# A change to a kernel

A Trainium2 kernel in raw Bass. Each change is traced through the code before it is run; then its result is given, and at the end why.

## The inputs

From the reference program:

~~~python
kernel_name = 'mk_prb_d1_jaxref_r8_53a8ca'
_drawn_inputs = setup_inputs
def setup_inputs(seed: int=0):
    np.random.seed(seed)
    _w = jnp.asarray
    def _L0_attn_setup():
        import math
        import jax, jax.numpy as jnp
        import numpy as np
        B, T, C, H = (1, 512, 128, 16)
        HD = C // H
        def get_slopes(n):
            def pow2(n):
                start = 2 ** (-2 ** (-(math.log2(n) - 3)))
                return [start * start ** i for i in range(n)]
            if math.log2(n).is_integer():
                return pow2(n)
            cp2 = 2 ** math.floor(math.log2(n))
            return pow2(cp2) + get_slopes(2 * cp2)[0::2][:n - cp2]
        key = jax.random.key(seed)
        ks = jax.random.split(key, 5)
        x = jax.random.normal(ks[0], (B, T, C), dtype=jnp.float32)
        mk = lambda k: 0.02 * jax.random.normal(k, (C, C), dtype=jnp.float32)
        return {'x': x, 'Wq': mk(ks[1]), 'bq': jnp.zeros((C,), jnp.float32), 'Wk': mk(ks[2]), 'bk': jnp.zeros((C,), jnp.float32), 'Wv': mk(ks[3]), 'bv': jnp.zeros((C,), jnp.float32), 'Wo': 0.02 / math.sqrt(24) * jax.random.normal(ks[4], (C, C), dtype=jnp.float32), 'bo': jnp.zeros((C,), jnp.float32)}
    _L0_attn_in = _L0_attn_setup()
    def _L0_ffn_setup():
        import jax, jax.numpy as jnp
        import numpy as np
        D_MODEL = 128
        HIDDEN = 512
        NUM_EXPERTS = 8
        TOP_K = 2
        DEPTH = 12
        DEPTH_SCALE = 1.0 / np.sqrt(DEPTH)
        key = jax.random.key(seed)
        k_x, k_r, k_g, k_u, k_d = jax.random.split(key, 5)
        s_in = 1.0 / np.sqrt(D_MODEL)
        s_hid = 1.0 / np.sqrt(HIDDEN)
        return {'x': jax.random.normal(k_x, (2, 256, D_MODEL), dtype=jnp.float32), 'Wr': jax.random.normal(k_r, (D_MODEL, NUM_EXPERTS), dtype=jnp.float32) * s_in, 'Wg': jax.random.normal(k_g, (NUM_EXPERTS, D_MODEL, HIDDEN), dtype=jnp.float32) * s_in, 'Wu': jax.random.normal(k_u, (NUM_EXPERTS, D_MODEL, HIDDEN), dtype=jnp.float32) * s_in, 'Wd': jax.random.normal(k_d, (NUM_EXPERTS, HIDDEN, D_MODEL), dtype=jnp.float32) * s_hid}
    _L0_ffn_in = _L0_ffn_setup()
    _d = {'L0_attn_x': _L0_attn_in['x'], 'L0_attn_Wq': _L0_attn_in['Wq'], 'L0_attn_bq': _L0_attn_in['bq'], 'L0_attn_Wk': _L0_attn_in['Wk'], 'L0_attn_bk': _L0_attn_in['bk'], 'L0_attn_Wv': _L0_attn_in['Wv'], 'L0_attn_bv': _L0_attn_in['bv'], 'L0_attn_Wo': _L0_attn_in['Wo'], 'L0_attn_bo': _L0_attn_in['bo'], 'L0_ffn_Wr': _L0_ffn_in['Wr'], 'L0_ffn_Wg': _L0_ffn_in['Wg'], 'L0_ffn_Wu': _L0_ffn_in['Wu'], 'L0_ffn_Wd': _L0_ffn_in['Wd']}
    _x0 = _d['L0_attn_x']
    _d['L0_attn_x'] = jax.random.normal(jax.random.fold_in(jax.random.key(seed), 1), (4, 1024, 128), dtype=_x0.dtype)
    del _x0
    return _d
def setup_inputs(seed=0):
    import zlib
    import numpy as np
    out = dict(_drawn_inputs(seed))
    spreads = {'L0_attn_bq': (0.0, 0.8),
     'L0_attn_bk': (0.0, 0.8),
     'L0_attn_bv': (0.0, 0.8),
     'L0_attn_bo': (0.0, 0.1)}
    factors = {'L0_attn_Wq': 8.0, 'L0_attn_Wk': 8.0, 'L0_attn_Wv': 8.0, 'L0_attn_Wo': 8.0}
    for name, (base, spread) in spreads.items():
        noise = np.random.default_rng([zlib.crc32(name.encode()), seed]).standard_normal(out[name].shape)
        drawn = base * np.exp(spread * noise) if base else spread * noise
        out[name] = jnp.asarray(drawn.astype(out[name].dtype))
    for name, factor in factors.items():
        out[name] = (out[name] * factor).astype(out[name].dtype)
    return out
~~~

## The kernel

This version passes the check below. Parts that the changes do not touch are left out, as marked.

~~~python
import numpy as np
import concourse.bass as bass
from concourse import mybir
from contextlib import ExitStack
fp32 = mybir.dt.float32
bf16 = mybir.dt.bfloat16
i32 = mybir.dt.int32
u32 = mybir.dt.uint32
u16 = mybir.dt.uint16
ALU = mybir.AluOpType
ACT = mybir.ActivationFunctionType
AX = mybir.AxisListType
P = 128
B, T, C = 4, 1024, 128
H, HD = 16, 8
N = B * T
NT = N // P
BT = T // P
HG = 4
NHG = H // HG
G = B * NHG
HALF = T // 2
QT = HALF // P
PARTS = 3
SPLIT = PARTS * PARTS * HD
ROW_ONE = SPLIT
ROW_ZERO = ROW_ONE + PARTS
ROW_MAX = 99
ROWS = ROW_MAX + PARTS
STEP = 5
STEPS = (P - 1) // STEP
ROWS_DIAG = ROWS + STEPS
E, TOPK, HID = 8, 2, 512
HC = HID // P
SLOT_TILES = N * TOPK // P + E
ROW = C + 2
PAD = 8
NEG = -3.0e38
EPS = 1e-5
DEPTH_SCALE = 1.0 / np.sqrt(12)
UNITS = 12
SEQ0 = UNITS * HG + 1
SEQ = UNITS * HG + 2
class Count:
    def __init__(self, c, i=None, a=0):
        self.c, self.i, self.a = c, i, a
    def __add__(self, k):
        return Count(self.c + k, self.i, self.a)
    def __mul__(self, k):
        return Count(self.c * k, self.i, self.a * k)
    def __floordiv__(self, k):
        assert self.a % k == 0
        return Count(self.c // k, self.i, self.a // k)
    def __mod__(self, k):
        assert self.a % k == 0
        return self.c % k
    def v(self):
        return self.c if self.i is None else self.i * self.a + self.c
def max_unit(u):
    if u < 4:
        return u, 0, P * (u + 1), True
    if u < 8:
        return u, 0, HALF, False
    return u - 4, 1, P * (u - 7), True
def prob_unit(u):
    if u < 4:
        return 0, u, P * u, True
    if u < 8:
        return 1, u - 4, 0, False
    return 1, u - 4, P * (u - 8), True
def truncated_parts(a):
    parts, rest = [], a.astype(np.float32)
    for _ in range(PARTS):
        bits = rest.view(np.uint32) & np.uint32(0xFFFF0000)
        parts.append((bits >> 16).astype(np.uint16))
        rest = rest - bits.view(np.float32)
    return parts
def constants(nc):
# ... lines 79 to 83 left out
    alibi = np.tile(parts, (B, 1, 1, 1))
# ... lines 85 to 94 left out
    before = np.where(i[:, None] < i[None, :], 0x3F80, 0).astype(np.uint16)
# ... lines 96 to 100 left out
def build(nc, x, Wq, bq, Wk, bk, Wv, bv, Wo, bo, Wr, Wg, Wu, Wd, out):
    alibi, eye, causal, before, fixed_q, fixed_k = [t.ap() for t in constants(nc)]
    q_split = nc.dram_tensor("q_split", [G, HG, (2 * PARTS - 1) * HD, T], bf16).ap()
    k_split = nc.dram_tensor("k_split", [G, HG, PARTS * HD, T], bf16).ap()
    slots = nc.dram_tensor("slots", [SLOT_TILES * P, ROW], fp32).ap()
    routed = nc.dram_tensor("routed", [N * TOPK + PAD * P, C], fp32).ap()
    ctx = ExitStack()
    with ctx:
        def sb(name, shape, dt=fp32):
            return ctx.enter_context(nc.sbuf_tensor(name, shape, dt))
        def sem(name):
            return ctx.enter_context(nc.semaphore(name))
        def sems(name, n=2):
            return [sem(f"{name}{i}") for i in range(n)]
        ps = ctx.enter_context(nc.psum_tensor("ps", [P, 8, HALF], fp32))
# ... lines 116 to 129 left out
        split = [a.bitcast(bf16).rearrange("p (s i t) -> p s i t", s=2, i=PARTS)
                 for a in (weights[:, 9 * T:12 * T], prob_sb[:, 0:3 * T])]
# ... lines 132 to 146 left out
        stat = sb("stat", [P, 5, BT])
        mx = sb("mx", [P, 2, HG * QT])
        mx_late = sb("mx_late", [P, HG * QT])
        mx_all = sb("mx_all", [P, HG * QT])
        mt = [sb(f"mt{i}", [HG * QT, PARTS, P], bf16) for i in range(2)]
        mrest = sb("mrest", [HG * QT, P])
        rden = sb("rden", [P, 2, HG * QT])
# ... lines 154 to 160 left out
        meta = sb("meta", [P, NT, TOPK, 3])
        tile_no = sb("tile_no", [1, SLOT_TILES])
        owner = sb("owner", [1, SLOT_TILES * E])
        owner_f = sb("owner_f", [1, SLOT_TILES])
        owner_i = sb("owner_i", [1, SLOT_TILES], i32)
        stage = [sb(f"stage{i}", [P, ROW]) for i in range(2)]
        stage_idx = [sb(f"stage_idx{i}", [P, 1], u32) for i in range(2)]
        padrow = sb("padrow", [P, PAD, ROW])
        row_in = [sb(f"row_in{i}", [P, ROW]) for i in range(4)]
        row_t = [sb(f"row_t{i}", [P, P]) for i in range(2)]
# ... lines 171 to 179 left out
        fin = [prob_sb[:, (4 + i) * HALF:(5 + i) * HALF] for i in range(2)]
        s_const, s_bias, s_fixed, s_ones, s_pad, s_padded, s_iota = [sem("s_" + n) for n in (
            "const", "bias", "fixed", "ones", "pad", "padded", "iota")]
        s_x, s_rest, s_part2, s_part3, s_split = [sems("s_" + n) for n in ("x", "rest", "part2", "part3", "split")]
        s_xc, s_sq, s_var, s_std, s_ln, s_xn, s_xt_ps, s_xt, s_qk_ps, s_qk, s_v_ps, s_v, s_lg_ps, s_lg = [
            sem("s_" + n) for n in ("xc", "sq", "var", "std", "ln", "xn", "xt_ps", "xt", "qk_ps", "qk", "v_ps", "v",
                                    "lg_ps", "lg")]
# ... lines 187 to 189 left out
        s_chunk = sem("s_chunk")
        s_read = sem("s_read")
        s_mx = sem("s_mx")
        s_mpart = sem("s_mpart")
# ... lines 194 to 211 left out
        s_routed = sems("s_routed")
        s_yres = sems("s_yres")
        s_acc, s_fin = sem("s_acc"), sem("s_fin")
        s_out = sems("s_out")
        block = ctx.enter_context(nc.Block())
        CONST = 12 * 16
        GROUP_LOAD = 7 * 16
        def wait_apart(eng, waited, count):
            eng.wait_ge(waited, count.v())
            if count.i is not None:
                eng.nop(nofuse=True)
        def loop_of_groups(eng, step, last):
            with eng.Fori(0, last // 2) as i:
                for k in range(2):
                    step(Count(1 + k, i, 2))
        def loop_of_slots(eng, step):
            for s in range(4):
                step(Count(s))
            with eng.Fori(0, SLOT_TILES // 4 - 2) as i:
                for k in range(4):
                    step(Count(4 + k, i, 4))
            for s in range(SLOT_TILES - 4, SLOT_TILES):
                step(Count(s))
        def turn0(g):
            return g * SEQ + SEQ0
        def chunk_turn(u, h):
            return HG * u + h + (u >= 1) + (u >= 5)
        MT1_TURN, MT0_TURN = HG, 5 * HG + 1
        @block.sync
        def _(sp):
            for b in range(2):
                sp.dma_start(xb[b].rearrange("p (j c) -> p j c", c=C),
                             x[b].rearrange("(j p) c -> p j c", p=P)).then_inc(s_x[b], 16)
            for dst, src in ((ident[:, :], eye), (wq_sb[:, :], Wq), (wk_sb[:, :], Wk), (wv_sb[:, :], Wv),
                             (wo_sb[:, :], Wo), (wr_sb[:, :], Wr), (before_sb[:, :].bitcast(u16), before),
                             (causal_sb[:, :], causal),
                             (bias_qk[:, 0:1], bq.rearrange("(c a) -> c a", a=1)),
                             (bias_qk[:, 1:2], bk.rearrange("(c a) -> c a", a=1)),
                             (bv_row[:, :], bv.rearrange("(a c) -> a c", a=1).to_broadcast([P, C])),
                             (bo_row[:, :], bo.rearrange("(a c) -> a c", a=1).to_broadcast([P, C]))):
                sp.dma_start(dst, src).then_inc(s_const, 16)
            def next_tokens(b):
                sp.wait_ge(s_xc, b - 1)
                sp.dma_start(xb[b % 2].rearrange("p (j c) -> p j c", c=C),
                             x[b].rearrange("(j p) c -> p j c", p=P)).then_inc(s_x[b % 2], 16)
            sp.wait_ge(s_pad, 2)
            for i in range(SLOT_TILES // PAD):
                sp.dma_start(slots[i * PAD * P:(i + 1) * PAD * P, :].rearrange("(j p) c -> p j c", p=P),
                             padrow[:, :, :]).then_inc(s_padded, 16)
            for stacks, fixed in ((qs, fixed_q), (ks, fixed_k)):
                for par in range(2):
                    sp.dma_start(stacks[par][ROW_ONE:ROWS_DIAG, :, :, :].rearrange("r f h t -> r (f h t)")
                                 .rearrange("r (m t) -> r m t", t=P).bitcast(u16),
                                 fixed.unsqueeze(1).to_broadcast([ROWS_DIAG - ROW_ONE, 2 * HG * QT, P])
                                 ).then_inc(s_fixed, 16)
            for b in range(B):
                if b + 2 < B:
                    next_tokens(b + 2)
                for s, dst in enumerate((q_split, k_split)):
                    sp.wait_ge(s_part3[s], b + 1)
                    mine = dst[b * NHG:(b + 1) * NHG].rearrange("g h r t -> (g h) r t")
                    for k in range(2 * PARTS - 1 if s == 0 else PARTS):
                        sp.dma_start(mine[:, k * HD:(k + 1) * HD, :],
                                     split[b % 2][:, s, k % PARTS, :]).then_inc(s_split[b % 2], 16)
            for i in range(2):
                sp.wait_ge(s_split[i], 8 * 16 * (B // 2))
            def load(g, hf):
                par = g % 2
                gi = g.v()
                lo = hf * HALF
                done = s_load[par][hf]
                for i in range(PARTS):
                    rows = slice(i * PARTS * HD, (i + 1) * PARTS * HD)
                    sp.dma_start(qs[par][rows, hf, :, :],
                                 q_split[bass.ds(gi, 1), :, i * HD:(i + PARTS) * HD, lo:lo + HALF]
                                 .rearrange("g h r t -> r (g h) t")).then_inc(done, 16)
                    sp.dma_start(ks[par][rows, hf, :, :],
                                 k_split[bass.ds(gi, 1), :, :, lo:lo + HALF]
                                 .rearrange("g h r t -> r (g h) t")).then_inc(done, 16)
                sp.dma_start(ks[par][ROW_ONE:ROW_ZERO, hf, :, :].bitcast(u16),
                             alibi[bass.ds(gi, 1), :, :, lo:lo + HALF]
                             .rearrange("g i h t -> i (g h) t")).then_inc(done, 16)
            def place_maxima(g, hf):
                sp.wait_ge(s_mt, (g * 2 + (hf + 1)).v())
                for i in range(PARTS):
                    dst = qs[g % 2][ROW_MAX + i:ROW_MAX + i + 1, hf, :, :].rearrange("p h t -> p (h t)")
                    sp.dma_start(dst.rearrange("p (m t) -> p m t", t=P), mt[hf][:, i, :]).then_inc(s_mrow[hf], 16)
            sp.wait_ge(s_fixed, 4 * 16)
            for g in range(2):
                for hf in range(2):
                    load(Count(g), hf)
            place_maxima(Count(0), 0)
            def expert_weights(g):
                e = (g + -1).v()
                at = e * HID
                sp.dma_start(wg_sb[:, bass.ds(at, HID)],
                             Wg[bass.ds(e, 1)].rearrange("e c h -> c (e h)")).then_inc(s_weights, 16)
                sp.dma_start(wu_sb[:, bass.ds(at, HID)],
                             Wu[bass.ds(e, 1)].rearrange("e c h -> c (e h)")).then_inc(s_weights, 16)
                sp.dma_start(wd_sb[:, bass.ds(at, HID)].rearrange("p (j c) -> p j c", c=C),
                             Wd[bass.ds(e, 1)].rearrange("e (j p) c -> p (e j) c", p=P)).then_inc(s_weights, 16)
            def step(g, loads=True, maxima=True, weights=False):
                place_maxima(g, 1)
                if maxima:
                    place_maxima(g + 1, 0)
                if weights:
                    expert_weights(g)
                if loads:
                    sp.wait_ge(s_score, (g * 24 + 16).v())
                    load(g + 2, 0)
                    sp.wait_ge(s_score, (g * 24 + 24).v())
                    load(g + 2, 1)
            step(Count(0))
            sp.wait_ge(s_lg_ps, B)
            with sp.Fori(0, E // 2) as i:
                for k in range(2):
                    step(Count(1 + k, i, 2), weights=True)
            with sp.Fori(E // 2, (G - 4) // 2) as i:
# ... lines 330 to 335 left out
            for b in range(B):
                sp.dma_start(xres[:, b * T:(b + 1) * T].rearrange("p (j c) -> p j c", c=C),
                             x[b].rearrange("(j p) c -> p j c", p=P)).then_inc(s_xres, 16)
            sp.wait_ge(s_padded, 16 * (SLOT_TILES // PAD))
            for r in range(TOPK):
                sp.wait_ge(s_scatter[r], 16 * NT)
            def rows(s):
                if s.a or s.c >= 4:
                    sp.wait_ge(s_y, (s + -3).v())
                    sp.wait_ge(s_yidx, (s + -3).v())
                at = s.v() * P if s.a == 0 else s.i * (s.a * P) + s.c * P
                sp.dma_start(row_in[s % 4][:, :], slots[bass.ds(at, P), :]).then_inc(s_row[s % 4], 16)
            for s in range(4):
                rows(Count(s))
            with sp.Fori(1, SLOT_TILES // 4) as i:
                for k in range(4):
                    rows(Count(k, i, 4))
            for r in range(TOPK):
                sp.wait_ge(s_routed[r], 16 * (SLOT_TILES // 2))
            for n in range(NT // QT):
                if n >= 2:
# ... lines 357 to 361 left out
        def _(pool):
            nc.gpsimd.memset(padrow[:, :, :], 0.0).then_inc(s_pad, 1)
            pool.wait_ge(s_pad, 1)
            nc.gpsimd.iota(padrow[:, :, C + 1], pattern=[[P, PAD]], base=N * TOPK, channel_multiplier=1,
                           allow_small_or_imprecise_dtypes=True).then_inc(s_pad, 1)
            nc.gpsimd.memset(ones_bf[:, :], 1.0).then_inc(s_ones, 1)
            for i in range(2):
                nc.gpsimd.memset(vs[i][:, :, :, :], 0.0).then_inc(s_ones, 1)
            pool.wait_ge(s_ones, 3)
            for i in range(2):
                nc.gpsimd.memset(vs[i][:, :, :, HD:HD + 1], 1.0).then_inc(s_ones, 1)
            nc.gpsimd.iota(eidx[:, :], pattern=[[0, NT], [1, E]], base=0, channel_multiplier=0,
                           allow_small_or_imprecise_dtypes=True).then_inc(s_iota, 1)
            nc.gpsimd.iota(tile_no[:, :], pattern=[[1, SLOT_TILES]], base=0, channel_multiplier=0,
                           allow_small_or_imprecise_dtypes=True).then_inc(s_iota, 1)
            nc.gpsimd.iota(meta[:, :, :, 1], pattern=[[TOPK * P, NT], [1, TOPK]], base=0, channel_multiplier=TOPK,
                           allow_small_or_imprecise_dtypes=True).then_inc(s_iota, 1)
            for b in range(B):
                parts = split[b % 2][:, 1]
                pool.wait_ge(s_qk, 4 * b + 4)
                if b:
                    pool.wait_ge(s_part3[1], b)
                nc.gpsimd.tensor_tensor(rest[1], full[1], parts[:, 0, :], ALU.subtract).then_inc(s_rest[1], 1)
                pool.wait_ge(s_rest[1], b + 1)
                nc.gpsimd.tensor_copy(parts[:, 1, :], rest[1]).then_inc(s_part2[1], 1)
                pool.wait_ge(s_part2[1], b + 1)
                nc.gpsimd.tensor_tensor(parts[:, 2, :], rest[1], parts[:, 1, :], ALU.subtract).then_inc(s_part3[1], 1)
            def copy_values(g):
                gi = g.v()
                at = gi * (BT * HG * HD)
                nc.gpsimd.tensor_copy(vs[g % 2][:, :, :, 0:HD].rearrange("p j c d -> p (j c) d"),
                                      vall[:, bass.ds(at, BT * HG * HD)].rearrange("p (m d) -> p m d", d=HD)
                                      ).then_inc(s_vcopy, 1)
            pool.wait_ge(s_v, 2 * B)
            copy_values(Count(0))
            pool.wait_ge(s_meta, 1)
            pool.wait_ge(s_padded, 16 * (SLOT_TILES // PAD))
            def scatter(g, k, r):
                n = g * 2 + k
                gi = g.v()
                if g.a or n.c >= 1:
                    wait_apart(pool, s_scatter[r], n * 16)
                nc.gpsimd.tensor_copy(stage[r][:, 0:C], xn[:, bass.ds(gi * (2 * C) + k * C, C)]).then_inc(s_staged, 1)
                mine = meta[:, bass.ds(gi * 2 + k, 1), r, :].rearrange("p a m -> p (a m)")
                nc.gpsimd.tensor_copy(stage[r][:, C:ROW], mine[:, 0:2]).then_inc(s_staged, 1)
                nc.gpsimd.tensor_copy(stage_idx[r][:, :], mine[:, 2:3]).then_inc(s_staged, 1)
                wait_apart(pool, s_staged, n * 6 + (3 * r + 3))
                pool.indirect_dma_start(slots[:, :], bass.IndirectOffsetOnAxis(ap=stage_idx[r][:, :], axis=0),
                                        stage[r][:, :], None).then_inc(s_scatter[r], 16)
            def step(g, values=True):
                if values:
                    if g.a or g.c:
                        wait_apart(pool, s_pv, g * UNITS)
                    copy_values(g + 1)
                diagonal = 0
                for u in range(UNITS):
                    if prob_unit(u)[3]:
                        diagonal += 1
                        wait_apart(pool, s_exp, g * 24 + (2 * u + 2))
                        first = prob[u % 2][:, :, 0:P]
                        nc.gpsimd.affine_select(out=first, in_=first, compare_op=ALU.is_ge, fill=0.0, base=0,
                                                pattern=[[0, HG], [1, P]], channel_multiplier=-1).then_inc(s_causal, 1)
                    elif u == 4:
                        for k in range(2):
                            for r in range(TOPK):
                                scatter(g, k, r)
# ... lines 428 to 430 left out
            def put(s):
                pool.wait_ge(s_yidx, (s + 1).v())
                wait_apart(pool, s_y, s + 1)
                pool.indirect_dma_start(routed[:, :], bass.IndirectOffsetOnAxis(ap=y_idx[s % 4][:, :], axis=0),
                                        y_out[s % 2][:, :], None).then_inc(s_routed[s % 2], 16)
            loop_of_slots(pool, put)
        @block.scalar
        def _(act):
            act.wait_ge(s_const, CONST)
            nc.scalar.mul(bias_q_scaled[:, :], bias_qk[:, 0:1], HD ** -0.5).then_inc(s_bias, 1)
            act.wait_ge(s_bias, 1)
            def norm(b):
                act.wait_ge(s_xc, b + 1)
                if b:
                    act.wait_ge(s_var, b)
                nc.scalar.activation(sq, xn[:, b * T:(b + 1) * T], ACT.Square).then_inc(s_sq, 1)
                act.wait_ge(s_var, b + 1)
                if b:
                    act.wait_ge(s_xn, b)
                nc.scalar.activation(stat[:, 2, :], stat[:, 1, :], ACT.Sqrt).then_inc(s_std, 1)
            norm(0)
            for b in range(B):
                for i in range(2):
                    act.wait_ge(s_xt_ps, 2 * b + i + 1)
                    if b >= 2 and i == 0:
                        act.wait_ge(s_lg_ps, b - 1)
                    nc.scalar.copy(xt[b % 2][:, i * HALF:(i + 1) * HALF], ps[:, i, :]).then_inc(s_xt, 1)
                if b + 1 < B:
                    norm(b + 1)
                for s in range(2):
                    act.wait_ge(s_qk_ps, 2 * b + s + 1)
                    if b:
                        act.wait_ge(s_part2[s], b)
                    if b >= 2:
                        act.wait_ge(s_split[b % 2], 8 * 16 * (b // 2))
                    src = ps[:, 2 + 2 * s:4 + 2 * s, :].rearrange("p a t -> p (a t)")
                    bias, scale = (bias_q_scaled[:, :], HD ** -0.5) if s == 0 else (bias_qk[:, 1:2], 1.0)
                    for dst in (full[s], split[b % 2][:, s, 0, :]):
                        nc.scalar.activation(dst, src, ACT.Identity, bias=bias, scale=scale).then_inc(s_qk, 1)
            act.wait_ge(s_gap, 1)
            nc.scalar.activation(rs[:, 4, :], rs[:, 3, :], ACT.Exp).then_inc(s_gap_exp, 1)
            act.wait_ge(s_split[1], 8 * 16 * (B // 2))
            def take_out(g, hf):
                act.wait_ge(s_pv, (g * UNITS + (4 if hf == 0 else UNITS)).v())
                nc.scalar.copy(ot[hf][:, :], ps[:, 6 + hf, :]).then_inc(s_ocopy, 1)
            def step(g):
                for u in range(UNITS):
                    q0 = prob_unit(u)[2]
                    n = HALF - q0
                    if g.a or g.c or u >= 2:
                        act.wait_ge(s_pv, (g * UNITS + (u - 1)).v())
                    for pair in range(2):
                        act.wait_ge(s_score, (g * 24 + (2 * u + pair + 1)).v())
                        nc.scalar.activation(prob[u % 2][:, 2 * pair:2 * pair + 2, 0:n],
                                             ps[:, 2 * pair:2 * pair + 2, 0:n], ACT.Exp).then_inc(s_exp, 1)
                    if u == 0 and (g.a or g.c):
                        take_out(g + -1, 1)
                    if u == 4:
                        take_out(g, 0)
            step(Count(0))
            loop_of_groups(act, step, G - 2)
            step(Count(G - 1))
            take_out(Count(G - 1), 1)
            def copy_row(s):
                act.wait_ge(s_row_ps, (s + 1).v())
                nc.scalar.copy(row_t[s % 2][:, :], ps[:, 4 + s % 2, 0:P]).then_inc(s_row_t, 1)
            copy_row(Count(0))
            copy_row(Count(1))
            act.wait_ge(s_pv, UNITS * G)
            for n in range(NT // QT):
                act.wait_ge(s_at_ps, n + 1)
# ... lines 502 to 504 left out
            def silu(s):
                act.wait_ge(s_gate_ps, (s + 1).v())
                if s.a or s.c >= 2:
                    act.wait_ge(s_hid, (s + -1).v())
                nc.scalar.activation(gate[s % 2][:, :], ps[:, s % 2, :], ACT.Silu).then_inc(s_gate, 1)
            def weigh(s):
                act.wait_ge(s_y_ps, (s + 1).v())
                if s.a or s.c >= 2:
                    act.wait_ge(s_routed[s % 2], (s // 2 * 16).v())
                nc.scalar.activation(y_out[s % 2][:, :], ps[:, 6 + s % 2, 0:C], ACT.Copy,
                                     scale=row_in[s % 4][:, C:C + 1]).then_inc(s_y, 1)
            act.wait_ge(s_res, NT // QT)
            silu(Count(0))
            def expert(s):
                peeled = not s.a
                if not peeled or s.c + 1 < SLOT_TILES:
                    silu(s + 1)
                if not peeled or s.c + 2 < SLOT_TILES:
                    copy_row(s + 2)
                weigh(s)
# ... lines 525 to 533 left out
        def _(dve):
            chain = [0]
            def link(ins):
                chain[0] += 1
                ins.then_inc(s_ln, 1)
                dve.wait_ge(s_ln, chain[0])
            inv, var, std, r, t = [stat[:, i, :] for i in range(5)]
            def col(a):
                return a.unsqueeze(2).to_broadcast([P, BT, C])
            def tiles(a):
                return a.rearrange("p (j c) -> p j c", c=C)
            def norm(b):
                dve.wait_ge(s_x[b % 2], 16 * (b // 2 + 1))
                link(nc.vector.tensor_reduce(inv, tiles(xb[b % 2]), AX.X, ALU.add))
                link(nc.vector.tensor_scalar(t, inv, 1.0 / C, None, ALU.mult))
                mine = tiles(xn[:, b * T:(b + 1) * T])
                nc.vector.tensor_tensor(mine, tiles(xb[b % 2]), col(t), ALU.subtract).then_inc(s_xc, 1)
                dve.wait_ge(s_sq, b + 1)
                link(nc.vector.tensor_reduce(inv, tiles(sq), AX.X, ALU.add))
# ... lines 553 to 559 left out
                link(nc.vector.tensor_tensor(t, t, r, ALU.mult))
                nc.vector.tensor_tensor(mine, mine, col(t), ALU.mult).then_inc(s_xn, 1)
            def split_queries(b):
                parts = split[b % 2][:, 0]
                dve.wait_ge(s_qk, 4 * b + 2)
                nc.vector.tensor_tensor(rest[0], full[0], parts[:, 0, :], ALU.subtract).then_inc(s_rest[0], 1)
                dve.wait_ge(s_rest[0], b + 1)
                nc.vector.tensor_copy(parts[:, 1, :], rest[0]).then_inc(s_part2[0], 1)
                dve.wait_ge(s_part2[0], b + 1)
                nc.vector.tensor_tensor(parts[:, 2, :], rest[0], parts[:, 1, :], ALU.subtract).then_inc(s_part3[0], 1)
            def values(b):
                dve.wait_ge(s_v_ps, b + 1)
                dst = vall[:, b * T:(b + 1) * T].rearrange("p (g j c) -> p j g c", g=NHG, j=BT)
                for i in range(2):
                    for j in range(4):
                        last = nc.vector.tensor_tensor(
                            dst[:, 4 * i + j],
                            ps[:, 6 + i, j * P:(j + 1) * P].rearrange("p (g c) -> p g c", g=NHG),
                            bv_row[:, :].rearrange("p (g c) -> p g c", g=NHG), ALU.add)
                    last.then_inc(s_v, 1)
                dve.wait_ge(s_lg_ps, b + 1)
                nc.vector.tensor_copy(logits[:, b * BT * E:(b + 1) * BT * E], ps[:, 0, 0:BT * E]).then_inc(s_lg, 1)
# ... lines 582 to 588 left out
            def by_token(a):
                return a.rearrange("p (n e) -> p n e", e=E)
            def over_e(a):
                return a.unsqueeze(2).to_broadcast([P, NT, E])
# ... lines 593 to 597 left out
            def top(values, best, pick):
                link(nc.vector.tensor_reduce(best, values, AX.X, ALU.max))
                link(nc.vector.tensor_tensor(hit, values, over_e(best), ALU.is_equal))
                link(nc.vector.scalar_tensor_tensor(work, hit, -float(E), ei, ALU.mult, ALU.add))
                link(nc.vector.tensor_reduce(idx, work, AX.X, ALU.min))
                link(nc.vector.tensor_scalar(idx, idx, float(E), None, ALU.add))
                link(nc.vector.tensor_tensor(pick, ei, over_e(idx), ALU.is_equal))
# ... lines 605 to 634 left out
            link(nc.vector.tensor_tensor(pos, by_token(counts),
                                         ex[:, 4, :].unsqueeze(1).to_broadcast([P, NT, E]), ALU.add))
            for k, pick in enumerate((pick1, pick2)):
                link(nc.vector.tensor_tensor(work, pick, pos, ALU.mult))
                last = nc.vector.tensor_reduce(meta[:, :, k, 2], work, AX.X, ALU.add)
# ... lines 640 to 642 left out
            own = owner[:, :].rearrange("p (n e) -> p n e", e=E)
            link(nc.vector.tensor_tensor(own, ex[0:1, 2, :].unsqueeze(1).to_broadcast([1, SLOT_TILES, E]),
                                         tile_no[:, :].unsqueeze(2).to_broadcast([1, SLOT_TILES, E]), ALU.is_le))
            link(nc.vector.tensor_reduce(owner_f[:, :], own, AX.X, ALU.add))
            nc.vector.tensor_scalar(owner_i[:, :], owner_f[:, :], float(E - 1), None, ALU.min).then_inc(s_owner, 1)
            def read_chunk(g, turn, u, h):
                qt, kh, n, diagonal = max_unit(u)
                dst = mx_late[:, :] if kh else mx[:, qt // QT, :]
                dst = dst[:, h * QT + qt % QT:h * QT + qt % QT + 1]
                src = ps[:, 4 + turn % 2, 0:n]
                if diagonal:
                    wait_apart(dve, s_chunk, turn + 1)
                else:
                    dve.wait_ge(s_chunk, (turn + 1).v())
                if diagonal:
                    ins = nc.vector.tensor_tensor_reduce(out=junk[turn % 2][:, 0:n], in0=src, in1=causal_sb[:, HALF - n:HALF],
                                                         scale=1.0, scalar=NEG, op0=ALU.add, op1=ALU.max,
                                                         accum_out=dst)
                else:
                    ins = nc.vector.tensor_reduce(dst, src, AX.X, ALU.max)
                ins.then_inc(s_read, 1)
            def join_maxima(g, turn):
                dve.wait_ge(s_read, turn.v())
                nc.vector.tensor_tensor(mx_all[:, :], mx[:, 1, :], mx_late[:, :], ALU.max).then_inc(s_mx, 1)
            def split_maxima(g, hf, turn):
                event = g * 2 + hf
                dve.wait_ge(s_chunk, (turn + 1).v())
                if g.a or g.c:
                    dve.wait_ge(s_mrow[hf], (g * (PARTS * 16)).v())
                src = ps[0:HG * QT, 4 + turn % 2, 0:P]
                dst = mt[hf]
                nc.vector.tensor_scalar(dst[:, 0, :], src, -1.0, None, ALU.mult).then_inc(s_mpart, 1)
                dve.wait_ge(s_mpart, (event * 2 + 1).v())
                nc.vector.scalar_tensor_tensor(mrest[:, :], src, -1.0, dst[:, 0, :], ALU.mult,
                                               ALU.subtract).then_inc(s_read, 1)
                dve.wait_ge(s_read, (turn + 1).v())
                nc.vector.tensor_copy(dst[:, 1, :], mrest[:, :]).then_inc(s_mpart, 1)
                dve.wait_ge(s_mpart, (event * 2 + 2).v())
                nc.vector.tensor_tensor(dst[:, 2, :], mrest[:, :], dst[:, 1, :], ALU.subtract).then_inc(s_mt, 1)
            def divide(g, hf):
                dve.wait_ge(s_ot, (g * 2 + (hf + 1)).v())
                src = ps[:, 6 + hf, :].rearrange("p (m w) -> p m w", w=32)
                nc.vector.reciprocal(rden[:, hf, :], src[:, :, HD]).then_inc(s_rden, 1)
                dve.wait_ge(s_rden, (g * 2 + (hf + 1)).v())
                at = g.v() * (BT * HG * HD) + hf * P
                nc.vector.tensor_tensor(attn[:, bass.ds(at, P)].rearrange("p (m d) -> p m d", d=HD),
                                        src[:, :, 0:HD],
                                        rden[:, hf, :].unsqueeze(2).to_broadcast([P, HG * QT, HD]),
                                        ALU.mult).then_inc(s_norm, 1)
            for u in range(UNITS):
                for h in range(HG):
                    read_chunk(Count(0), Count(HG * u + h), u, h)
            join_maxima(Count(0), Count(UNITS * HG))
            split_maxima(Count(0), 0, Count(UNITS * HG))
            def step(g, ahead=True):
                turn = turn0(g)
                for u in range(UNITS):
                    if ahead:
                        for h in range(HG):
                            read_chunk(g + 1, turn + chunk_turn(u, h), u, h)
                    if u == 0:
                        split_maxima(g, 1, turn + (MT1_TURN if ahead else 0))
                    if u == 2 and (g.a or g.c):
                        divide(g + -1, 1)
                    if u == 4 and ahead:
                        split_maxima(g + 1, 0, turn + MT0_TURN)
                    if u == 6:
                        divide(g, 0)
                if ahead:
                    join_maxima(g + 1, turn + SEQ)
            def copy_weights(s):
                if s.a or s.c >= 2:
                    dve.wait_ge(s_up_ps, (s + -1).v())
                e = dve.value_load(owner_i[0:1, bass.ds(s.v(), 1)], min_val=0, max_val=E - 1)
                both = weights[:, 0:2 * E * HID].rearrange("p (w x) -> p w x", w=2)
                nc.vector.tensor_copy(wgu[s % 2].rearrange("p (w x) -> p w x", w=2),
                                      both[:, :, bass.ds(e * HID, HID)]).then_inc(s_wgu, 1)
            step(Count(0))
            loop_of_groups(dve, step, G - 2)
            step(Count(G - 1), ahead=False)
            dve.wait_ge(s_xres, B * 16)
# ... lines 724 to 735 left out
            def gather_heads(n):
                b, hf = divmod(n, 2)
                if n >= 2:
                    dve.wait_ge(s_at_ps, n - 1)
                src = attn[:, b * T:(b + 1) * T].rearrange("p (g j c) -> p j g c", g=NHG, j=BT)
                dst = heads[n % 2][:, :].rearrange("p (j g c) -> p j g c", j=QT, g=NHG)
                nc.vector.tensor_copy(dst, src[:, hf * QT:(hf + 1) * QT]).then_inc(s_heads, 1)
            gather_heads(0)
            gather_heads(1)
# ... lines 745 to 750 left out
            def multiply(s):
                dve.wait_ge(s_gate, (s + 1).v())
                dve.wait_ge(s_up_ps, (s + 1).v())
                if s.a or s.c >= 2:
                    dve.wait_ge(s_y_ps, (s + -1).v())
                nc.vector.tensor_tensor(hid[s % 2][:, :], ps[:, 2 + s % 2, :], gate[s % 2][:, :],
                                        ALU.mult).then_inc(s_hid, 1)
            def expert(s):
                peeled = not s.a
                multiply(s)
                if not peeled or s.c + 2 < SLOT_TILES:
                    copy_weights(s + 2)
                dve.wait_ge(s_row[s % 4], (s // 4 * 16 + 16).v())
                if not peeled or s.c >= 4:
                    dve.wait_ge(s_routed[s % 2], (s // 2 * 16 + -16).v())
                nc.vector.tensor_copy(y_idx[s % 4][:, :], row_in[s % 4][:, C + 1:C + 2]).then_inc(s_yidx, 1)
            loop_of_slots(dve, expert)
            for n in range(NT // QT):
                dve.wait_ge(s_yres[n % 2], 16 * (n // 2 + 1))
                y = yres[n % 2].rearrange("p (j r c) -> p j r c", r=TOPK, c=C)
                mine = tiles(xn[:, n * HALF:(n + 1) * HALF])
                nc.vector.tensor_tensor(mine, mine, y[:, :, 0, :], ALU.add).then_inc(s_acc, 1)
                dve.wait_ge(s_acc, n + 1)
                if n >= 2:
                    dve.wait_ge(s_out[n % 2], 16 * (n // 2))
                nc.vector.tensor_tensor(tiles(fin[n % 2]), mine, y[:, :, 1, :], ALU.add).then_inc(s_fin, 1)
        @block.tensor
        def _(pe):
            pe.wait_ge(s_const, CONST)
            for b in range(B):
# ... lines 781 to 789 left out
                pe.wait_ge(s_xt, 2 * b + 2)
                for s, w in enumerate((wq_sb, wk_sb)):
                    if b:
                        pe.wait_ge(s_qk, 4 * (b - 1) + 2 * s + 2)
                    for i in range(2):
                        last = nc.tensor.matmul(ps[:, 2 + 2 * s + i, :], w[:, :],
# ... lines 796 to 810 left out
            nc.tensor.matmul(ps[:, 1, 0:NT * E], ones_bf[:, :], mask_bf[:, :], start=True, stop=True
                             ).then_inc(s_count, 1)
            def chunk(g, turn, u, h):
                qt, kh, n, _ = max_unit(u)
                if turn.a or turn.c >= 2:
                    pe.wait_ge(s_read, (turn + -1).v())
                nc.tensor.matmul(ps[:, 4 + turn % 2, 0:n],
                                 qs[g % 2][0:ROW_MAX, qt // QT, h, (qt % QT) * P:(qt % QT + 1) * P],
                                 ks[g % 2][0:ROW_MAX, kh, h, 0:n], start=True, stop=True).then_inc(s_chunk, 1)
            def wait_stacks(g, u):
                if u in (0, 4):
                    pe.wait_ge(s_load[g % 2][u // 4], (g // 2 * GROUP_LOAD + GROUP_LOAD).v())
            def transpose_maxima(src, turn):
                pe.wait_ge(s_read, (turn + -1).v())
                nc.tensor.transpose(ps[0:HG * QT, 4 + turn % 2, 0:P], src, ident[:, :]).then_inc(s_chunk, 1)
            def scores(g, u, pair):
                hf, kt, q0, diagonal = prob_unit(u)
                if pair == 0 and u in (0, 4):
                    pe.wait_ge(s_mrow[u // 4], (g * (PARTS * 16) + PARTS * 16).v())
                if g.a or g.c or u:
                    pe.wait_ge(s_exp, (g * 24 + (2 * u + pair - 1)).v())
                pieces = [(ROWS_DIAG, q0, q0 + P)] * diagonal + [(ROWS, q0 + P * diagonal, HALF)]
                for h in (2 * pair, 2 * pair + 1):
                    for rows, lo, hi in pieces:
                        if lo < hi:
                            last = nc.tensor.matmul(ps[:, h, lo - q0:hi - q0],
                                                    ks[g % 2][0:rows, kt // QT, h, (kt % QT) * P:(kt % QT + 1) * P],
                                                    qs[g % 2][0:rows, hf, h, lo:hi], start=True, stop=True)
                last.then_inc(s_score, 1)
            def products(g, u, piece):
                hf, kt, q0, diagonal = prob_unit(u)
                lo = q0 + piece * 2 * P
                hi = min(lo + 2 * P, HALF)
                if lo >= HALF:
                    return
                if piece == 0:
                    if diagonal:
                        pe.wait_ge(s_causal, (g * 8 + (u + 1 if u < 4 else u - 3)).v())
                    else:
                        pe.wait_ge(s_exp, (g * 24 + (2 * u + 2)).v())
                    if u == 0:
                        pe.wait_ge(s_vcopy, (g + 1).v())
                    if u in (0, 4) and (g.a or g.c):
                        pe.wait_ge(s_norm, (g * 2 + (-1 if u == 0 else 0)).v())
                for h in range(HG):
                    last = nc.tensor.matmul(ps[32 * h:32 * h + 32, 6 + hf, lo:hi], vs[g % 2][:, kt, h, :],
                                            prob[u % 2][:, h, lo - q0:hi - q0],
                                            start=(kt == 0 and piece == 0),
                                            stop=(kt == (QT - 1 if hf == 0 else BT - 1)))
                if hi == HALF:
                    last.then_inc(s_pv, 1)
            def transpose_result(g, hf):
                pe.wait_ge(s_ocopy, (g * 2 + (hf + 1)).v())
                for j in range(QT):
                    last = nc.tensor.transpose(ps[:, 6 + hf, j * P:(j + 1) * P], ot[hf][:, j * P:(j + 1) * P],
                                               ident[:, :])
                last.then_inc(s_ot, 1)
            pe.wait_ge(s_ones, 5)
            pe.wait_ge(s_fixed, 4 * 16)
            for u in range(UNITS):
                wait_stacks(Count(0), u)
                for h in range(HG):
                    chunk(Count(0), Count(HG * u + h), u, h)
            pe.wait_ge(s_read, 4 * HG)
            transpose_maxima(mx[:, 0, :], Count(UNITS * HG))
            pe.wait_ge(s_meta, 1)
            for pair in range(2):
                scores(Count(0), 0, pair)
            def step(g, ahead=True):
                turn = turn0(g)
                for u in range(UNITS):
                    if ahead:
                        wait_stacks(g + 1, u)
                    for pair in range(2):
                        if ahead:
                            chunk(g + 1, turn + chunk_turn(u, pair), u, pair)
                        if u + 1 < UNITS:
                            scores(g, u + 1, pair)
                        elif ahead:
                            scores(g + 1, 0, pair)
                    for piece in range(2):
                        if ahead:
                            chunk(g + 1, turn + chunk_turn(u, 2 + piece), u, 2 + piece)
                        products(g, u, piece)
                    if u == 0:
                        pe.wait_ge(s_mx, (g + 1).v())
                        transpose_maxima(mx_all[:, :], turn + (MT1_TURN if ahead else 0))
                    if u == 2 and (g.a or g.c):
                        transpose_result(g + -1, 1)
                    if u == 4 and ahead:
                        pe.wait_ge(s_read, (turn + (chunk_turn(3, HG - 1) + 1)).v())
                        transpose_maxima(mx[:, 0, :], turn + MT0_TURN)
                    if u == 6:
                        transpose_result(g, 0)
# ... lines 905 to 908 left out
            def expert_of(s):
                return pe.value_load(owner_i[0:1, bass.ds(s.v(), 1)], min_val=0, max_val=E - 1)
            def transpose_row(s):
                pe.wait_ge(s_row[s % 4], (s // 4 * 16 + 16).v())
                if s.a or s.c >= 2:
                    pe.wait_ge(s_row_t, (s + -1).v())
                nc.tensor.transpose(ps[:, 4 + s % 2, 0:P], row_in[s % 4][:, 0:C], ident[:, :]).then_inc(s_row_ps, 1)
# ... lines 916 to 918 left out
            def transpose_heads(n):
                if n >= 2:
                    pe.wait_ge(s_at, n - 1)
                pe.wait_ge(s_heads, n + 1)
                for j in range(QT):
                    last = nc.tensor.transpose(ps[:, n % 2, j * P:(j + 1) * P], heads[n % 2][:, j * P:(j + 1) * P],
                                               ident[:, :])
                last.then_inc(s_at_ps, 1)
# ... lines 927 to 941 left out
            def gate_up(s):
                pe.wait_ge(s_wgu, (s + 1).v())
                pe.wait_ge(s_row_t, (s + 1).v())
                if s.a or s.c >= 2:
                    pe.wait_ge(s_hid, (s + -1).v())
                for w, done in enumerate((s_gate_ps, s_up_ps)):
                    for j in range(HC):
                        at = w * HID + j * P
                        last = nc.tensor.matmul(ps[:, 2 * w + s % 2, j * P:(j + 1) * P], wgu[s % 2][:, at:at + P],
                                                row_t[s % 2][:, :], start=True, stop=True)
                    last.then_inc(done, 1)
            def down(s):
                e = expert_of(s)
                pe.wait_ge(s_hid, (s + 1).v())
                if s.a or s.c >= 2:
                    pe.wait_ge(s_y, (s + -1).v())
                for j in range(HC):
                    last = nc.tensor.matmul(ps[:, 6 + s % 2, 0:C], hid[s % 2][:, j * P:(j + 1) * P],
                                            wd_sb[:, bass.ds(e * HID + j * C, C)], start=(j == 0), stop=(j == HC - 1))
                last.then_inc(s_y_ps, 1)
            gate_up(Count(0))
            def expert(s):
                peeled = not s.a
                if not peeled or s.c + 1 < SLOT_TILES:
                    gate_up(s + 1)
                if not peeled or s.c + 2 < SLOT_TILES:
                    transpose_row(s + 2)
                down(s)
            loop_of_slots(pe, expert)
_INS = ['L0_attn_x', 'L0_attn_Wq', 'L0_attn_bq', 'L0_attn_Wk', 'L0_attn_bk', 'L0_attn_Wv', 'L0_attn_bv',
        'L0_attn_Wo', 'L0_attn_bo', 'L0_ffn_Wr', 'L0_ffn_Wg', 'L0_ffn_Wu', 'L0_ffn_Wd']
def kernel(**inputs):
# ... lines 974 to 979 left out
    for name in _INS:
        a = _np.ascontiguousarray(inputs[name])
        arrays[f"in_{name}"] = a
        args.append(nc.dram_tensor(f"in_{name}", a.shape, _mybir.dt.from_np(a.dtype), kind="ExternalInput").ap())
    out = nc.dram_tensor("out_0", (B, T, C), _mybir.dt.float32, kind="ExternalOutput").ap()
# ... lines 985 to 988 left out
~~~

## The check

Each version is built for the chip and then run in the instruction-level simulator with its race detector on. The run must end, and the outputs must be finite and agree with the reference within bounds. A version can fail by a data race, a semaphore race, a deadlock, NaN or inf, wrong values, a read of memory that it has not written, or a refusal by the build. The simulator fills memory that was never written with NaN and refuses most reads of bytes that still belong to an earlier tile. The race detector takes semaphore waits and drains, with what follows from them, as order. Queue order serves between TensorE's matmuls and transposes, except in the row-tile case below; on another engine it does not order a compute instruction's write after an earlier compute instruction's read, whatever the distance. It also counts as data races, when nothing orders them, two engines on one PSUM bank and 32-partition quadrant, reads included; two matmuls from different row tiles of one tiling mode into one bank and quadrant; and two Pool instructions in which different Q7 cores both read or both write the same 16 partitions, the cores being counted from each operand's start partition. A wait on an engine's compute instruction covers its earlier compute instructions. Most reads of SBUF or PSUM bytes last written under another tensor's name are refused, padding included.

## Change 1, to the kernel above

~~~diff
--- before.py
+++ after.py
@@ -236,6 +236,8 @@
             return g * SEQ + SEQ0
         def chunk_turn(u, h):
             return HG * u + h + (u >= 1) + (u >= 5)
+        def first_turn(u, h):
+            return HG * u + h + (u >= 5)
         MT1_TURN, MT0_TURN = HG, 5 * HG + 1
         @block.sync
         def _(sp):
@@ -254,27 +256,12 @@
                 sp.wait_ge(s_xc, b - 1)
                 sp.dma_start(xb[b % 2].rearrange("p (j c) -> p j c", c=C),
                              x[b].rearrange("(j p) c -> p j c", p=P)).then_inc(s_x[b % 2], 16)
-            sp.wait_ge(s_pad, 2)
-            for i in range(SLOT_TILES // PAD):
-                sp.dma_start(slots[i * PAD * P:(i + 1) * PAD * P, :].rearrange("(j p) c -> p j c", p=P),
-                             padrow[:, :, :]).then_inc(s_padded, 16)
             for stacks, fixed in ((qs, fixed_q), (ks, fixed_k)):
                 for par in range(2):
                     sp.dma_start(stacks[par][ROW_ONE:ROWS_DIAG, :, :, :].rearrange("r f h t -> r (f h t)")
                                  .rearrange("r (m t) -> r m t", t=P).bitcast(u16),
                                  fixed.unsqueeze(1).to_broadcast([ROWS_DIAG - ROW_ONE, 2 * HG * QT, P])
                                  ).then_inc(s_fixed, 16)
-            for b in range(B):
-                if b + 2 < B:
-                    next_tokens(b + 2)
-                for s, dst in enumerate((q_split, k_split)):
-                    sp.wait_ge(s_part3[s], b + 1)
-                    mine = dst[b * NHG:(b + 1) * NHG].rearrange("g h r t -> (g h) r t")
-                    for k in range(2 * PARTS - 1 if s == 0 else PARTS):
-                        sp.dma_start(mine[:, k * HD:(k + 1) * HD, :],
-                                     split[b % 2][:, s, k % PARTS, :]).then_inc(s_split[b % 2], 16)
-            for i in range(2):
-                sp.wait_ge(s_split[i], 8 * 16 * (B // 2))
             def load(g, hf):
                 par = g % 2
                 gi = g.v()
@@ -291,15 +278,28 @@
                 sp.dma_start(ks[par][ROW_ONE:ROW_ZERO, hf, :, :].bitcast(u16),
                              alibi[bass.ds(gi, 1), :, :, lo:lo + HALF]
                              .rearrange("g i h t -> i (g h) t")).then_inc(done, 16)
+            for b in range(B):
+                if b + 2 < B:
+                    next_tokens(b + 2)
+                for s, dst in enumerate((q_split, k_split)):
+                    sp.wait_ge(s_part3[s], b + 1)
+                    mine = dst[b * NHG:(b + 1) * NHG].rearrange("g h r t -> (g h) r t")
+                    for k in range(2 * PARTS - 1 if s == 0 else PARTS):
+                        sp.dma_start(mine[:, k * HD:(k + 1) * HD, :],
+                                     split[b % 2][:, s, k % PARTS, :]).then_inc(s_split[b % 2], 16)
+                if b == 1:
+                    sp.wait_ge(s_split[0], 8 * 16)
+                    sp.wait_ge(s_fixed, 4 * 16)
+                    for g in range(2):
+                        for hf in range(2):
+                            load(Count(g), hf)
+            for i in range(2):
+                sp.wait_ge(s_split[i], 8 * 16 * (B // 2))
             def place_maxima(g, hf):
                 sp.wait_ge(s_mt, (g * 2 + (hf + 1)).v())
                 for i in range(PARTS):
                     dst = qs[g % 2][ROW_MAX + i:ROW_MAX + i + 1, hf, :, :].rearrange("p h t -> p (h t)")
                     sp.dma_start(dst.rearrange("p (m t) -> p m t", t=P), mt[hf][:, i, :]).then_inc(s_mrow[hf], 16)
-            sp.wait_ge(s_fixed, 4 * 16)
-            for g in range(2):
-                for hf in range(2):
-                    load(Count(g), hf)
             place_maxima(Count(0), 0)
             def expert_weights(g):
                 e = (g + -1).v()
@@ -470,6 +470,10 @@
             act.wait_ge(s_gap, 1)
             nc.scalar.activation(rs[:, 4, :], rs[:, 3, :], ACT.Exp).then_inc(s_gap_exp, 1)
             act.wait_ge(s_split[1], 8 * 16 * (B // 2))
+            act.wait_ge(s_pad, 2)
+            for i in range(SLOT_TILES // PAD):
+                act.dma_start(slots[i * PAD * P:(i + 1) * PAD * P, :].rearrange("(j p) c -> p j c", p=P),
+                             padrow[:, :, :]).then_inc(s_padded, 16)
             def take_out(g, hf):
                 act.wait_ge(s_pv, (g * UNITS + (4 if hf == 0 else UNITS)).v())
                 nc.scalar.copy(ot[hf][:, :], ps[:, 6 + hf, :]).then_inc(s_ocopy, 1)
@@ -691,9 +695,10 @@
                                         ALU.mult).then_inc(s_norm, 1)
             for u in range(UNITS):
                 for h in range(HG):
-                    read_chunk(Count(0), Count(HG * u + h), u, h)
-            join_maxima(Count(0), Count(UNITS * HG))
-            split_maxima(Count(0), 0, Count(UNITS * HG))
+                    read_chunk(Count(0), Count(first_turn(u, h)), u, h)
+                if u == 4:
+                    split_maxima(Count(0), 0, Count(5 * HG))
+            join_maxima(Count(0), Count(UNITS * HG + 1))
             def step(g, ahead=True):
                 turn = turn0(g)
                 for u in range(UNITS):
@@ -867,12 +872,13 @@
                 last.then_inc(s_ot, 1)
             pe.wait_ge(s_ones, 5)
             pe.wait_ge(s_fixed, 4 * 16)
+            pe.wait_ge(s_qk, 4 * B)
             for u in range(UNITS):
                 wait_stacks(Count(0), u)
                 for h in range(HG):
-                    chunk(Count(0), Count(HG * u + h), u, h)
-            pe.wait_ge(s_read, 4 * HG)
-            transpose_maxima(mx[:, 0, :], Count(UNITS * HG))
+                    chunk(Count(0), Count(first_turn(u, h)), u, h)
+                if u == 4:
+                    transpose_maxima(mx[:, 0, :], Count(5 * HG))
             pe.wait_ge(s_meta, 1)
             for pair in range(2):
                 scores(Count(0), 0, pair)
~~~

### Trace

1. Hunks, in order.
   - `first_turn(u, h)` is new: turn numbers for group 0.
   - SP loses the `padrow` to `slots` DMAs and the wait on `s_pad`.
   - The split stores move below `load`. At `b == 1` SP waits `s_split[0]` 128 and `s_fixed` 64, then loads groups 0 and 1 into `qs`/`ks`.
   - The old load loop and its `s_fixed` wait go.
   - ACT gains the wait on `s_pad` and nine DMAs incrementing `s_padded`.
   - DVE moves `split_maxima(0, 0)` to turn 20, and `join_maxima` gets 49.
   - PE gains `s_qk` 16, renumbers its chunks, and moves the transpose to turn 20, bank 4.

2. Do the early loads read stored data? Groups 0 and 1 lie in `dst[b * NHG:(b + 1) * NHG]` with b=0 (groups 0..3). Batch 0 issues 5+3=8 DMAs on `s_split[0]`, which is 128. Batch 2 is the next to increment that semaphore, and SP issues it only after this wait. So 128 can only mean that all of batch 0 has landed, in line with the Trainium skill's DMA page, where only the full increment shows landed data. Batches 2 and 3 store to groups 8..15, which are disjoint from the loaded ones.

3. Are `qs`/`ks` free that early? The fixed DMAs already wrote rows 72..126 of all four stacks before the split stores in the old order. Any 128-partition preamble buffer beneath them would have collided there. The alibi rows 72..74 of `ks` are overwritten by `load` after `sp.wait_ge(s_fixed, 4 * 16)`, and four fixed DMAs give 64. The definitions of `qs` and `ks` are left out.

4. Can SP block at b=1? `s_part3[*]` 2 needs ACT, DVE and Pool at b=1, whose tokens were loaded at the start. `next_tokens(3)` is issued before the new wait, and ACT at b=2 waits `s_split[0]` 128, already issued. No cycle arises. After b=3 the waits for 256 on both `s_split` remain ahead of `place_maxima` and `expert_weights`.

5. What did the late load order for others? Formerly `s_load` implied that every batch was finished. Chunks write banks 4 and 5, which ACT reads for k at b=3 through `ps[:, 2 + 2 * s:4 + 2 * s, :]`. The added `pe.wait_ge(s_qk, 4 * B)` asks 16, and ACT makes 4 per batch, 16 in all. This also covers banks 2 and 3, which `scores` writes for heads 2 and 3. Banks 0, 1, 6 and 7 were read by DVE before `s_meta`, which PE still awaits before `scores`.

6. Later writers over the split buffers: ACT's `prob` writes follow its own `s_split[1]` 256. Everything behind `scores` follows `s_mrow[0]` 48, incremented by `place_maxima`, which SP issues after both 256 waits. That leaves DVE's first-phase writes: `mx`, `mx_late`, `mx_all`, `mrest` and `mt` have their own `sb` allocations; `junk` is defined in omitted lines, so whether it shares bytes with `split`, `full` or `rest` cannot be closed here.

7. Turn numbers. u=0..4 give 0..19, the transpose takes 20, u=5 starts at 21, and u=11, h=3 gives 48. PE increments `s_chunk` 20 times and then for the transpose, so DVE's `s_chunk` wait in `split_maxima` is 21 and matches. A middle trip, turn 21 in bank 5, waits `s_read` 20, so turn 19 has been read. Turn 22 in bank 4 waits 21.

8. Does 21 cover both DVE reads of bank 4? `split_maxima` reads `src` for `dst[:, 0, :]`, waits `s_mpart` 1, then reads it again in the instruction that increments `s_read` to 21. So turn 22 cannot write over either read, and DVE and PE stay out of one bank together.

9. Is `mx[:, 0, :]` complete at the transpose? It holds qt 0..3, written at turns 0..15, needing `s_read` 16. The removed `pe.wait_ge(s_read, 4 * HG)` asked that; `transpose_maxima` itself waits turn−1 = 19, which is stronger and also frees bank 4 of turn 18. The next writes of `mx[:, 0, :]` come in `step(0)`, after DVE has waited on the transpose's `s_chunk`.

10. Join: u=4..7 write `mx[:, 1, :]` and u=8..11 write `mx_late`, the last at turn 48. `join_maxima` waits 49: 48 chunk reads plus one from `mrest`. The count exists and includes the last read. Then `turn0(0)` = 49, bank 5. Its chunk waits 48, so turn 47, the last bank 5 use, has been read; turn 50 waits 49 for turn 48 in bank 4.

11. Same-engine hazards on DVE. `junk[turn % 2]` is reused two turns on: DVE waits `s_chunk` turn+1, and that chunk waited `s_read` turn−1, so the earlier write is finished. `mrest` is next written at turn 53, in `split_maxima(0, 1)`. Its wait on `s_chunk` 54 leads through PE to `s_read` 52, on DVE instructions behind the earlier `mrest` reader. `mt[0]` is next written for group 1 after `s_mrow[0]` 48.

12. Does early `place_maxima(0, 0)` collide with chunks 21..48? It writes `qs` partitions 99..101, while chunks read `0:ROW_MAX`, partitions 0..98. No byte is shared. `scores` reads 0:102 or 0:127 only after `s_mrow[0]` 48. `s_mt` runs 1 for (0,0), 2 for (0,1), 3 for (1,0), in SP's waiting order.

13. The `slots` fill on ACT: the DMA page allows plain DMAs from ACT. `act.wait_ge(s_pad, 2)` covers the memset and the iota of `padrow`. 72//8 = 9 DMAs give 144, which Pool awaits before `scatter` and SP before `rows`. ACT reaches them after `s_gap` and `s_split[1]` 256, neither of which needs `s_padded` in the printed lines; Pool's wait sits after `s_meta` and the `copy_values(0)` that feeds PE. No cycle.

14. Forecast: the counts, bank hand-overs and stores close on printed lines. The riskiest new access is the chunk writes into banks 4 and 5 before batches 2 and 3 are stored, closed by `pe.wait_ge(s_qk, 4 * B)`. The remaining doubt is a data race through a hidden alias of `junk`. A pass is expected.

Verdict before the run: it passes the check (chance of passing: 86 in 100).

### Result

The version passed the check.

## Why change 1 passed

A near version failed with a data race:

~~~text
PsumBankConflict: PSUM bank conflict (core 0): PE WRITE(ps) and the earlier Activation READ(ps) both use PSUM bank 4, partitions 0-31, and nothing orders them: the earlier instruction is Activation instruction #33 and engine PE is only synchronized with Activation instructions through #31.
Prior Instruction I-1312 : ACT Activation out=[dt.bfloat16@prob_sb_set+3072:[[8192, 128], [1, 1024]]] in=[dt.float32@ps_set+2048:[[4096, 128], [1, 1024]], dt.float32@bias_qk_set+1:[[2, 128], [1, 1]], 1, 0] func=ActivationFunctionType.Identity  update:S[s_qk]++1
[cut]
~~~

From that version to this one:

~~~diff
--- before.py
+++ after.py
@@ -873,4 +873,5 @@
             pe.wait_ge(s_ones, 5)
             pe.wait_ge(s_fixed, 4 * 16)
+            pe.wait_ge(s_qk, 4 * B)
             for u in range(UNITS):
                 wait_stacks(Count(0), u)
~~~

Without its `s_qk` wait, the change would let group 0's chunks run before ACT has read the last key projection out of PSUM. SP now calls `load(Count(g), hf)` at `b == 1`, so `wait_stacks` no longer implies that batch 3 is done. Chunk turns 0 and 1 write PSUM banks 4 and 5 with no `s_read` wait. ACT reads those banks for the keys through `ps[:, 2 + 2 * s:4 + 2 * s, :]` with s=1. The added `pe.wait_ge(s_qk, 4 * B)` asks for 16, and the last of the 16 ACT increments is that of batch 3's second key activation.

The near version lacks only that line. Its message names a PE write and a read by ACT instruction #33 on bank 4, with PE synchronized only through #31. The ACT read starts at `ps_set+2048`, which is bank 4, writes `prob_sb_set+3072`, the key half of `split[1]`, and updates `s_qk`. Counting ACT's instructions in the code makes #33 batch 3's last activation. The PE write is likely chunk turn 0.

In the kernel before the change, SP loaded only after the split stores of all batches. The deciding rule, that two engines on one bank and quadrant need an order, is in the message and in the Trainium skill's PSUM page.

On a chip. No chip run of this version is shown, and a pass in the simulator leaves that open.

The trace in hindsight. The forecast was right. Step 5 decided it: 4 increments per batch give 16, and `pe.wait_ge(s_qk, 4 * B)` protects banks 4 and 5. The near version's message confirms that exact hand-over. The recounts in steps 7 to 10 hold: transpose at turn 20, last chunk at 48, `s_read` 49 at the join, `turn0(0)` 49. So do 8 DMAs for 128 in step 2, and 9 DMAs for 144 in step 13. 

Steps 3 and 6 touch left-out definitions, of `qs`/`ks` and of `junk`. The pass settles both doubts for the simulator: no race was reported on those buffers.

To carry over. When loads are moved ahead of the end of an earlier phase, list which PSUM banks the first consumers write and check that a wait covers the last batch's reads of those banks, since the late load may have been the only order.
